# Reordering the first and last experts of the MoE phase across Pool, ScalarE, TensorE and VectorE, with a plain first scatter

A Trainium2 kernel in raw Bass, reviewed for correctness before it was run.

## The reference

~~~python
import numpy as np
import jax
import jax.numpy as jnp
def _softmax(x, axis=-1):
    return jax.nn.softmax(x, axis=axis)
def _gelu(x):
    return jax.nn.gelu(x, approximate=True)
def _silu(x):
    return jax.nn.silu(x)
def _sigmoid(x):
    return jax.nn.sigmoid(x)
def _layernorm(x, axis=-1, eps=1e-05):
    m = jnp.mean(x, axis=axis, keepdims=True)
    v = jnp.var(x, axis=axis, keepdims=True)
    return (x - m) / jnp.sqrt(v + eps)
def _scatter_add(tgt, idx, src, axis=0):
    return tgt.at[idx].add(src)
def _segment_sum(src, seg, n):
    return jax.ops.segment_sum(src, seg, n)
kernel_name = 'mk_metaformer_d1_conv_nchw512_r4_dc0041'
def setup_inputs(seed: int=0):
    np.random.seed(seed)
    _w = jnp.asarray
    def _rec_inputs():
        import jax
        import jax.numpy as jnp
        _gk = jax.random.key(seed)
        x = -0.0002091 + 1 * jax.random.normal(jax.random.fold_in(_gk, 1), (16, 128, 28, 28), jnp.float32)
        return x
    x = _rec_inputs()
    def _L0_conv_setup():
        import jax, jax.numpy as jnp
        import numpy as np
        from jax import lax
        EPS = 1e-05
        DW_THRESH = 4.0
        PW_THRESH = 0.001
        C_IN = 128
        C_OUT = 128
        def _bn(x, g, b, m, v):
            inv = g * lax.rsqrt(v + EPS)
            return x * inv[None, :, None, None] + (b - m * inv)[None, :, None, None]
        def _prune(x, thresh):
            amax = jnp.max(jnp.abs(x), axis=(2, 3), keepdims=True)
            return jnp.where(amax < thresh, jnp.zeros_like(x), x)
        key = jax.random.key(seed)
        ks = jax.random.split(key, 8)
        B, H, W = (16, 28, 28)
        x = jax.random.normal(ks[0], (B, C_IN, H, W), dtype=jnp.float32)
        dw_w = jax.random.normal(ks[1], (C_IN, 1, 3, 3), dtype=jnp.float32) * 0.1
        dw_b = jax.random.normal(ks[2], (C_IN,), dtype=jnp.float32) * 0.1
        bn1_g = jnp.ones((C_IN,), jnp.float32)
        bn1_b = jnp.zeros((C_IN,), jnp.float32)
        bn1_m = jnp.zeros((C_IN,), jnp.float32)
        bn1_v = jnp.ones((C_IN,), jnp.float32)
        pw_w = jax.random.normal(ks[3], (C_OUT, C_IN, 1, 1), dtype=jnp.float32) * 0.05
        pw_b = jax.random.normal(ks[4], (C_OUT,), dtype=jnp.float32) * 0.1
        bn2_g = jnp.ones((C_OUT,), jnp.float32)
        bn2_b = jnp.zeros((C_OUT,), jnp.float32)
        bn2_m = jnp.zeros((C_OUT,), jnp.float32)
        bn2_v = jnp.ones((C_OUT,), jnp.float32)
        return dict(x=x, dw_w=dw_w, dw_b=dw_b, bn1_g=bn1_g, bn1_b=bn1_b, bn1_m=bn1_m, bn1_v=bn1_v, pw_w=pw_w, pw_b=pw_b, bn2_g=bn2_g, bn2_b=bn2_b, bn2_m=bn2_m, bn2_v=bn2_v)
    _L0_conv_all = _L0_conv_setup()
    _L0_conv_in = {k: v for k, v in _L0_conv_all.items() if k in ('dw_w', 'dw_b', 'bn1_g', 'bn1_b', 'bn1_m', 'bn1_v', 'pw_w', 'pw_b', 'bn2_g', 'bn2_b', 'bn2_m', 'bn2_v')}
    del _L0_conv_all
    def _L0_ffn_setup():
        import jax, jax.numpy as jnp
        import numpy as np
        B, T, D = (4, 2048, 128)
        E, F, CAP = (8, 512, 1024)
        key = jax.random.key(seed)
        ks = jax.random.split(key, 6)
        s = 0.02
        return {'x': jax.random.normal(ks[0], (B, T, D), dtype=jnp.float32), 'Wr': jax.random.normal(ks[1], (D, E), dtype=jnp.float32) * s, 'W1': jax.random.normal(ks[2], (E, D, F), dtype=jnp.float32) * s, 'b1': jax.random.normal(ks[3], (E, F), dtype=jnp.float32) * s, 'W2': jax.random.normal(ks[4], (E, F, D), dtype=jnp.float32) * s, 'b2': jax.random.normal(ks[5], (E, D), dtype=jnp.float32) * s}
    _L0_ffn_all = _L0_ffn_setup()
    _L0_ffn_in = {k: v for k, v in _L0_ffn_all.items() if k in ('Wr', 'W1', 'b1', 'W2', 'b2')}
    del _L0_ffn_all
    return {'x': x, 'L0_conv_dw_w': _L0_conv_in['dw_w'], 'L0_conv_dw_b': _L0_conv_in['dw_b'], 'L0_conv_bn1_g': _L0_conv_in['bn1_g'], 'L0_conv_bn1_b': _L0_conv_in['bn1_b'], 'L0_conv_bn1_m': _L0_conv_in['bn1_m'], 'L0_conv_bn1_v': _L0_conv_in['bn1_v'], 'L0_conv_pw_w': _L0_conv_in['pw_w'], 'L0_conv_pw_b': _L0_conv_in['pw_b'], 'L0_conv_bn2_g': _L0_conv_in['bn2_g'], 'L0_conv_bn2_b': _L0_conv_in['bn2_b'], 'L0_conv_bn2_m': _L0_conv_in['bn2_m'], 'L0_conv_bn2_v': _L0_conv_in['bn2_v'], 'L0_ffn_Wr': _L0_ffn_in['Wr'], 'L0_ffn_W1': _L0_ffn_in['W1'], 'L0_ffn_b1': _L0_ffn_in['b1'], 'L0_ffn_W2': _L0_ffn_in['W2'], 'L0_ffn_b2': _L0_ffn_in['b2']}
def reference(x, L0_conv_dw_w, L0_conv_dw_b, L0_conv_bn1_g, L0_conv_bn1_b, L0_conv_bn1_m, L0_conv_bn1_v, L0_conv_pw_w, L0_conv_pw_b, L0_conv_bn2_g, L0_conv_bn2_b, L0_conv_bn2_m, L0_conv_bn2_v, L0_ffn_Wr, L0_ffn_W1, L0_ffn_b1, L0_ffn_W2, L0_ffn_b2):
    import jax
    import jax.numpy as jnp
    def _L0_conv_ref(x, dw_w, dw_b, bn1_g, bn1_b, bn1_m, bn1_v, pw_w, pw_b, bn2_g, bn2_b, bn2_m, bn2_v):
        import jax, jax.numpy as jnp
        import numpy as np
        from jax import lax
        EPS = 1e-05
        DW_THRESH = 4.0
        PW_THRESH = 0.001
        C_IN = 128
        C_OUT = 128
        def _bn(x, g, b, m, v):
            inv = g * lax.rsqrt(v + EPS)
            return x * inv[None, :, None, None] + (b - m * inv)[None, :, None, None]
        def _prune(x, thresh):
            amax = jnp.max(jnp.abs(x), axis=(2, 3), keepdims=True)
            return jnp.where(amax < thresh, jnp.zeros_like(x), x)
        dn = ('NCHW', 'OIHW', 'NCHW')
        h = lax.conv_general_dilated(x, dw_w, window_strides=(1, 1), padding=((1, 1), (1, 1)), feature_group_count=C_IN, dimension_numbers=dn)
        h = h + dw_b[None, :, None, None]
        h = jax.nn.relu(_bn(h, bn1_g, bn1_b, bn1_m, bn1_v))
        h = _prune(h, DW_THRESH)
        h = lax.conv_general_dilated(h, pw_w, window_strides=(1, 1), padding=((0, 0), (0, 0)), dimension_numbers=dn)
        h = h + pw_b[None, :, None, None]
        h = jax.nn.relu(_bn(h, bn2_g, bn2_b, bn2_m, bn2_v))
        h = _prune(h, PW_THRESH)
        return h
    def _L0_ffn_ref(x, Wr, W1, b1, W2, b2):
        import jax, jax.numpy as jnp
        import numpy as np
        B, T, D = (4, 2048, 128)
        E, F, CAP = (8, 512, 1024)
        Bb, Tt, Dd = x.shape
        N = Bb * Tt
        C = min(CAP, N)
        x_flat = x.reshape(N, Dd)
        logits = x_flat @ Wr
        probs = jax.nn.softmax(logits, axis=0)
        vals, idx = jax.lax.top_k(probs.T, C)
        selected = x_flat[idx]
        h = jax.nn.gelu(jnp.einsum('ecd,edf->ecf', selected, W1) + b1[:, None, :], approximate=False)
        out_e = jnp.einsum('ecf,efd->ecd', h, W2) + b2[:, None, :]
        weighted = vals[..., None] * out_e
        output = jnp.zeros_like(x_flat).at[idx.reshape(-1)].add(weighted.reshape(-1, Dd))
        return output.reshape(Bb, Tt, Dd)
    def _gn(v, G=32, eps=1e-05):
        B_, C_, H_, W_ = v.shape
        g = v.reshape(B_, G, C_ // G, H_, W_)
        m = jnp.mean(g, axis=(2, 3, 4), keepdims=True)
        s = jnp.var(g, axis=(2, 3, 4), keepdims=True)
        return ((g - m) / jnp.sqrt(s + eps)).reshape(v.shape)
    def _ln_c(v, eps=1e-06):
        m = jnp.mean(v, axis=1, keepdims=True)
        s = jnp.var(v, axis=1, keepdims=True)
        return (v - m) / jnp.sqrt(s + eps)
    def _ln_t(v, eps=1e-05):
        m = jnp.mean(v, axis=-1, keepdims=True)
        s = jnp.var(v, axis=-1, keepdims=True)
        return (v - m) / jnp.sqrt(s + eps)
    def _to_tokens(v):
        B_, C_, H_, W_ = v.shape
        return v.reshape(B_, C_, H_ * W_).transpose(0, 2, 1)
    def _from_tokens(t, like):
        B_, C_, H_, W_ = like.shape
        return t.transpose(0, 2, 1).reshape(B_, C_, H_, W_)
    x = x + _L0_conv_ref(_ln_c(x), L0_conv_dw_w, L0_conv_dw_b, L0_conv_bn1_g, L0_conv_bn1_b, L0_conv_bn1_m, L0_conv_bn1_v, L0_conv_pw_w, L0_conv_pw_b, L0_conv_bn2_g, L0_conv_bn2_b, L0_conv_bn2_m, L0_conv_bn2_v)
    t = _to_tokens(x)
    t = t + _L0_ffn_ref(_ln_t(t), L0_ffn_Wr, L0_ffn_W1, L0_ffn_b1, L0_ffn_W2, L0_ffn_b2)
    x = _from_tokens(t, x)
    return x
_drawn_inputs = setup_inputs
def setup_inputs(seed=0):
    import zlib
    import numpy as np
    out = dict(_drawn_inputs(seed))
    spreads = {'L0_conv_bn1_g': (1.0, 0.2),
     'L0_conv_bn1_b': (0.0, 0.1),
     'L0_conv_bn1_m': (0.0, 0.1),
     'L0_conv_bn1_v': (1.0, 0.2),
     'L0_conv_bn2_g': (1.0, 0.6),
     'L0_conv_bn2_b': (0.0, 0.1),
     'L0_conv_bn2_m': (0.0, 0.1),
     'L0_conv_bn2_v': (1.0, 0.6)}
    factors = {'L0_ffn_Wr': 64.0,
     'L0_ffn_W1': 64.0,
     'L0_ffn_b1': 64.0,
     'L0_ffn_W2': 64.0,
     'L0_ffn_b2': 64.0}
    for name, (base, spread) in spreads.items():
        noise = np.random.default_rng([zlib.crc32(name.encode()), seed]).standard_normal(out[name].shape)
        drawn = base * np.exp(spread * noise) if base else spread * noise
        out[name] = jnp.asarray(drawn.astype(out[name].dtype))
    for name, factor in factors.items():
        out[name] = (out[name] * factor).astype(out[name].dtype)
    return out
~~~

## The kernel before

This version passed the check below.

Parts that the change does not touch are left out, as marked.

~~~python
from contextlib import ExitStack
import concourse.bass as bass
from concourse import mybir
ALU = mybir.AluOpType
ACT = mybir.ActivationFunctionType
AX_X = mybir.AxisListType.X
F32 = mybir.dt.float32
F16 = mybir.dt.float16
I32 = mybir.dt.int32
U32 = mybir.dt.uint32
ds = bass.ds
B, C, H, W = 16, 128, 28, 28
HW = H * W
P = 112
TPI = HW // P
TILES = B * TPI
N = B * HW
E, F, CAP = 8, 512, 1024
SB = CAP // 128
FT = F // 128
ROW = C + E
HALF = HW // 2
LINES = H // 2
PW = W + 2
HS = CAP // 2
DW_THRESH, PW_THRESH = 4.0, 0.001
BN_EPS, LN_C_EPS, LN_T_EPS = 1e-5, 1e-6, 1e-5
BANK_TILES = (range(4), range(4, TPI))
PE_TAPS = 4
TAPS = [(dy, dx) for dy in range(3) for dx in range(3)]
DVE_TAPS = len(TAPS) - PE_TAPS
LOOP_FIRST, LOOP_END, LAST_PAIR = 3, B // 2 - 1, B // 2 + 3
ROUNDS = 16
OFFSET = HW / 2
LIMIT = float(CAP - B * OFFSET)
UNROLL = 5
ENDS = 4
# ... lines 38 to 47 left out
def image(pair, u, lag):
# ... lines 49 to 51 left out
    return active, img, o % 2, use
def since(number, first):
    return not isinstance(number, int) or number >= first
def build(nc, x, dw_w, dw_b, bn1_g, bn1_b, bn1_m, bn1_v, pw_w, pw_b, bn2_g, bn2_b, bn2_m, bn2_v,
# ... lines 56 to 60 left out
    with ExitStack() as ctx:
        def sb(name, shape, dt=F32):
            return ctx.enter_context(nc.sbuf_tensor(name, shape, dt))
        def sem(name):
            return ctx.enter_context(nc.semaphore(name))
        def pair_of(name):
            return [sem(f"{name}{q}") for q in range(2)]
        rows_dram = nc.dram_tensor("token_rows", (N, ROW), F32).ap()
        y_dram = nc.dram_tensor("moe_sum", (N, C), F32).ap()
        rows_t = rows_dram.rearrange("(p i t) c -> p i t c", p=P, t=TPI)
        y_t = y_dram.rearrange("(p i t) c -> p i t c", p=P, t=TPI)
        psA, psB, psC, psD = (ctx.enter_context(nc.psum_tensor(f"ps{n}", [128, 2, 512], F32)) for n in "ABCD")
# ... lines 73 to 210 left out
        s_inv1, s_inv3, s_tapn, s_sdi, s_pd, s_odd, s_sgn = (sem(n) for n in (
            "ln_inverse", "row_inverse", "inner_taps", "search_inner", "slot_count", "odd_dist_ready", "signs_summed"))
        s_pool, s_act = sem("pool_past_waits"), sem("act_past_waits")
        ctx.enter_context(nc.allow_low_precision(reason="a partition's counts are whole numbers up to HW: fp16 holds them exactly"))
        block = ctx.enter_context(nc.Block())
        PM = 9
        @block.sync
        def _(sp):
# ... lines 219 to 250 left out
            def load_w(e, q):
                sp.dma_start(w1[:, q:q + 1, :], w1_d[:, ds(e, 1), :]).then_inc(s_w1[q], 16)
                sp.dma_start(w2[:, q, :].rearrange("p (t d) -> p t d", d=C),
                             w2_d[:, ds(e, 1), :, :].rearrange("p e t d -> p (e t) d")).then_inc(s_w2[q], 16)
            for q in range(2):
                load_w(q, q)
            with sp.Fori(0, E // 2 - 1) as pair:
                for q in range(2):
                    sp.wait_ge(s_l2, pair * 4 + 2 * q + 2)
                    load_w(pair * 2 + (q + 2), q)
            sp.wait_ge(s_sca[0], 16 * SB * E // 2)
            sp.wait_ge(s_sca[1], 16 * SB * E // 2)
            def load_y(img, k):
                sp.dma_start(y_in[k].rearrange("p (t c) -> p t c", c=C),
# ... lines 265 to 276 left out
        def _(pool):
            nc.gpsimd.memset(ident[:, :], 0.0)
            nc.gpsimd.memset(eps_c[:, :], LN_C_EPS)
            nc.gpsimd.memset(eps_t[:, :], LN_T_EPS).then_inc(s_cz, 1)
            pool.wait_ge(s_cz, 1)
            nc.gpsimd.affine_select(out=ident[:, :], in_=ident[:, :], compare_op=ALU.not_equal, fill=1.0,
                                    base=0, pattern=[[-1, 128]], channel_multiplier=1).then_inc(s_ident, 1)
            nc.gpsimd.memset(avg[:, :], 1.0 / C).then_inc(s_avg, 1)
            nc.gpsimd.memset(ones[:, :], 1.0)
            nc.gpsimd.memset(limits[:, 0:1], -DW_THRESH)
            nc.gpsimd.memset(limits[:, 1:2], -PW_THRESH)
            nc.gpsimd.memset(cnt[:, 0:3], -OFFSET)
            nc.gpsimd.memset(cnt[:, 3:4], 0.0)
            nc.gpsimd.memset(sign_sum[:, :], 0.0)
            nc.gpsimd.memset(prefix[:, :], 0)
            nc.gpsimd.memset(x_pad[:, :, :], 0.0)
            nc.gpsimd.memset(zero_rows[:, :], 0.0)
            nc.gpsimd.iota(tile_row[:, :], pattern=[[1, TPI], [TPI, B]], base=0, channel_multiplier=0,
                           allow_small_or_imprecise_dtypes=True)
            nc.gpsimd.iota(part_i[:, 0:1], pattern=[[0, 1]], base=0, channel_multiplier=1)
            nc.gpsimd.iota(mod_i[:, :], pattern=[[-1, 128]], base=128, channel_multiplier=1)
            nc.gpsimd.iota(one_bit[:, :], pattern=[[1, 2]], base=0, channel_multiplier=0)
            nc.gpsimd.iota(round_bits[:, :], pattern=[[1, 4]], base=0, channel_multiplier=0)
            nc.gpsimd.iota(slot_row[:, :], pattern=[[1, CAP]], base=0, channel_multiplier=0,
                           allow_small_or_imprecise_dtypes=True)
            nc.gpsimd.iota(slot_col[:, :], pattern=[[128, SB]], base=0, channel_multiplier=1,
                           allow_small_or_imprecise_dtypes=True).then_inc(s_const, 1)
            def gather(e, q, use):
                for b in range(SB):
                    if b % 4 == 0:
                        pool.wait_ge(s_idx, e * 2 + (b // 4 + 1))
                        pool.sem_inc(s_pool, 1)
                    nc.gpsimd.indirect_dma_start(
                        out=picked[:, q, b, :], out_offset=None, in_=rows_dram,
                        in_offset=bass.IndirectOffsetOnAxis(ap=gather_idx[:, q, b:b + 1], axis=0),
                    ).then_inc(s_gat[b // 4][q], 16)
            def scatter(e, q, use):
                pool.wait_ge(s_si, e + 1)
                if q == 1 or since(e, 1):
                    pool.wait_ge(s_sca[1 - q], (use + q) * (16 * SB))
                for b in range(SB):
                    if b % 4 == 0:
                        pool.wait_ge(s_yr, e * 2 + (b // 4 + 1))
                        pool.sem_inc(s_pool, 1)
                    nc.gpsimd.indirect_dma_start(
                        out=y_dram, out_offset=bass.IndirectOffsetOnAxis(ap=scatter_idx[:, q, b:b + 1], axis=0),
                        in_=y_rows[:, q, b, :], in_offset=None, compute_op=ALU.add,
                    ).then_inc(s_sca[q], 16)
            for q in range(2):
                pool.wait_ge(s_rows[q], 16 * B // 2)
            pool.wait_ge(s_yz, 16 * B)
            for q in range(2):
                gather(q, q, 0)
            def gather_next(e, q):
                pool.wait_ge(s_pt, e * 2 + 2)
                pool.wait_ge(s_ge, e + 1)
                gather(e + 2, q, None)
            for q in range(2):
                gather_next(q, q)
                scatter(q, q, 0)
            with pool.Fori(1, E // 2 - 1) as pair:
                for q in range(2):
                    gather_next(pair * 2 + q, q)
                    scatter(pair * 2 + q, q, pair)
            for q in range(2):
                scatter(E - 2 + q, q, E // 2 - 1)
        @block.scalar
        def _(act):
            act.dma_start(pw_raw[:, :], pw_w.rearrange("o c h w -> o (c h w)")).then_inc(s_w, 16)
            act.dma_start(wr_raw[:, :], Wr).then_inc(s_w, 16)
            act.dma_start(b1_raw[:, :], b1.rearrange("e (t f) -> (e t) f", f=128)).then_inc(s_w, 16)
            act.dma_start(b2_raw[:, :], b2).then_inc(s_w, 16)
            def step(pair, u):
                on2, img2, q2, _ = image(pair, u, 2)
                on3, img3, q3, _ = image(pair, u, 3)
                on5, img5, q5, use5 = image(pair, u, 5)
                on, img, q, use = image(pair, u, 0)
                def norm_rows():
                    act.wait_ge(s_sc3, img5 + 1)
                    if since(img5, 2):
                        act.wait_ge(s_rows[q5], use5 * 16)
                    for t in range(TPI):
# ... lines 359 to 361 left out
                def second_activation():
                    if since(img3, 2):
                        act.wait_ge(s_x1, img3 - 1)
                    for h in range(2):
# ... lines 366 to 457 left out
            act.wait_ge(s_odd, 1)
            with act.Fori(0, (ROUNDS - 1) // UNROLL) as turn:
                for k in range(UNROLL):
                    count_signs(turn * UNROLL + k)
            def take_turned(e, h):
                act.wait_ge(s_pt, e * 2 + h + 1)
                nc.scalar.activation(picked_T[:, h * HS:(h + 1) * HS], psA[:, h, :], ACT.Copy).then_inc(s_ptc, 1)
            def gate_exps(e, q, use):
                for h in range(2):
                    act.wait_ge(s_gat[h][q], use * (8 * SB) + 8 * SB)
                if since(e, 1):
                    act.wait_ge(s_gt, e)
                act.sem_inc(s_act, 1)
                nc.scalar.activation(gate_e[:, :], picked[:, q, :, ds(C + e, 1)].rearrange("s b a -> s (b a)"),
                                     ACT.Exp, bias=neg_max[:, ds(e, 1)]).then_inc(s_ge, 1)
            def load_gelu():
                nc.scalar.activation(warm[:, :], eps_c[:, :], ACT.Gelu)
            def gelus(e, h):
                for f in range(FT):
                    act.wait_ge(s_l1, e * (2 * FT) + (h * FT + f + 1))
                    act.sem_inc(s_act, 1)
                    nc.scalar.activation(hid[:, f, h * HS:(h + 1) * HS], hidden_bank[f], ACT.Gelu,
                                         bias=b1_T[:, ds(e * FT + f, 1)]).then_inc(s_gelu, 1)
            def expert(e, q, use, another):
                for h in range(2):
                    if isinstance(e, int) and e == 0:
                        take_turned(e, h)
                    gelus(e, h)
                if isinstance(e, int) and e == 0:
                    gate_exps(e, q, use)
                if another:
                    for h in range(2):
                        take_turned(e + 1, h)
                    gate_exps(e + 1, 1 - q, use + q)
                    load_gelu()
            load_gelu()
            act.wait_ge(s_sd, 9)
            for q in range(2):
                expert(q, q, 0, True)
            with act.Fori(1, E // 2 - 1) as pair:
                for q in range(2):
                    expert(pair * 2 + q, q, pair, True)
            for q in range(2):
                expert(E - 2 + q, q, E // 2 - 1, q == 0)
            with act.Fori(0, B // ENDS) as turn:
                for k in range(ENDS):
                    act.wait_ge(s_fa, turn * ENDS + k + 1)
                    act.dma_start(out_d[:, ds(turn * ENDS + k, 1), :], o_img[k]).then_inc(s_fo[k], 16)
        @block.tensor
        def _(pe):
            pe.wait_ge(s_ident, 1)
            def turn_weights():
                pe.wait_ge(s_avg, 1)
                pe.wait_ge(s_w, 64)
                nc.tensor.transpose(psB[:, 0, 0:128], pw_raw[:, :], ident[:, :])
                nc.tensor.transpose(psB[:, 0, 128:128 + E * FT], b1_raw[:, :], ident[0:E * FT, 0:E * FT])
                nc.tensor.transpose(psB[:, 0, 256:256 + E], b2_raw[:, :], ident[0:E, 0:E])
                nc.tensor.matmul(psB[:, 0, 384:384 + E], avg[:, :], wr_raw[:, :], start=True, stop=True).then_inc(s_wps, 1)
            def conv_half(img, q, h):
                if since(img, 1):
# ... lines 518 to 525 left out
            def step(pair, u):
# ... lines 527 to 544 left out
                if on3:
# ... lines 546 to 550 left out
                    for h in range(2):
                        nc.tensor.matmul(psB[:, h, 0:HALF], pw_masked[:, q, :], act1[:, q, h * HALF:(h + 1) * HALF],
                                         start=True, stop=True).then_inc(s_pw, 1)
                on, img, q, use = image(pair, u, 4)
                if on:
# ... lines 556 to 597 left out
            pe.wait_ge(s_sd, 1)
            nc.tensor.transpose(psB[0:1, 0, 0:128], bmax[:, 0:1], ident[:, :]).then_inc(s_sp, 1)
            pe.wait_ge(s_sd, 2)
            nc.tensor.transpose(psB[:, 0, 128:129], mrow[:, 2, :], ident[0:1, 0:1]).then_inc(s_sp, 1)
            pe.wait_ge(s_n3, B - 1)
            by_expert = logits[:, :].rearrange("p (k e) -> p e k", e=E)
# ... lines 604 to 607 left out
            pe.wait_ge(s_se, 1)
            nc.tensor.matmul(psB[:, 1, 0:1], same_expert[:, :], zsum[:, :], start=True, stop=True).then_inc(s_sp, 1)
            def totals(r, signed):
                if signed:
# ... lines 612 to 615 left out
                nc.tensor.matmul(psA[:, 0, 0:columns], same16[:, :], cnt[:, 0:columns], start=not signed, stop=True)\
                    .then_inc(s_tot, 1)
            with pe.Fori(0, (ROUNDS - 1) // UNROLL) as turn:
                for k in range(UNROLL):
                    totals(turn * UNROLL + k, True)
            totals(ROUNDS - 1, False)
            totals(ROUNDS, False)
            pe.wait_ge(s_sd, 7)
            for n in range(4):
                ins = nc.tensor.transpose(psB[:, 0, n * 128:(n + 1) * 128], tcol[:, n:n + 1].to_broadcast([128, 128]), ident[:, :])
            ins.then_inc(s_sp, 1)
            def ties(e):
                pe.wait_ge(s_pm, e * PM + 3)
                nc.tensor.matmul(psD[0:P, 0, 120:121], before[:, :], s_eqr[:, P - 1:P], start=True, stop=True).then_inc(s_tie1, 1)
            def slots_before(e):
                pe.wait_ge(s_pm, e * PM + 7)
                nc.tensor.matmul(psD[0:P, 0, 121:122], before[:, :], s_rank[:, P - 1:P], start=True, stop=True).then_inc(s_cex, 1)
            def slot_ranks(e):
                pe.wait_ge(s_own, e + 1)
                for b in range(SB):
                    ins = nc.tensor.matmul(psD[:, b // 4, (b % 4) * 128:(b % 4) * 128 + P + 1], s_in[:, b * 128:(b + 1) * 128],
                                           s_abs[:, :], start=True, stop=True)
                    if b % 4 == 3:
                        ins.then_inc(s_g, 1)
            def turn_picked(e, q, use, h):
                if since(e, 2):
                    pe.wait_ge(s_yr, e * 2 - 2)
                pe.wait_ge(s_gat[h][q], use * (8 * SB) + 8 * SB)
                for b in range(4):
                    ins = nc.tensor.transpose(psA[:, h, b * 128:(b + 1) * 128], picked[:, q, h * 4 + b, 0:C], ident[:, :])
                ins.then_inc(s_pt, 1)
            pe.wait_ge(s_ltc, 2)
            for e in range(2):
                if e:
                    pe.wait_ge(s_idx, e * 2)
                ties(e)
                slots_before(e)
                if e:
                    turn_picked(0, 0, 0, 0)
                slot_ranks(e)
            def hidden(e, q, h, after):
                pe.wait_ge(s_ptc, e * 2 + h + 1)
                for f in range(FT):
                    if h == 1:
                        pe.wait_ge(s_gelu, e * (2 * FT) + f + 1)
                    elif since(e, 1):
                        if f < 2:
                            pe.wait_ge(s_gelu, e * (2 * FT) + f - 3)
                        else:
                            pe.wait_ge(s_yb, e * 4 + 2 * f - 6)
                    nc.tensor.matmul(hidden_bank[f], w1[:, q, f * 128:(f + 1) * 128], picked_T[:, h * HS:(h + 1) * HS],
                                     start=True, stop=True).then_inc(s_l1, 1)
                    if f in after:
                        after[f](e + 2)
            def down(e, q, h):
                pe.wait_ge(s_gelu, e * (2 * FT) + (FT + 3 + h))
                for f in range(FT):
                    ins = nc.tensor.matmul(psC[:, h, :], w2[:, q, f * C:(f + 1) * C], hid[:, f, h * HS:(h + 1) * HS],
                                           start=(f == 0), stop=(f == FT - 1))
                ins.then_inc(s_l2, 1)
            def back(e, h, another):
                if another:
                    pe.wait_ge(s_ptc, e * 2 + h + 3)
                for b in range(4):
                    if b % 2 == 0:
                        pe.wait_ge(s_yb, e * 4 + (2 * h + b // 2 + 1))
                    ins = nc.tensor.transpose(psA[:, h, b * 128:(b + 1) * 128], y_T[:, h * HS + b * 128:h * HS + (b + 1) * 128], ident[:, :])
                ins.then_inc(s_bt, 1)
            def first_ties(e):
                pe.wait_ge(s_idx, e * 2)
                ties(e)
            def expert(e, q, use, ahead, another):
                pe.wait_ge(s_w1[q], use * 16 + 16)
                for h in range(2):
                    if isinstance(e, int) and e == 0 and h == 1:
                        turn_picked(e, q, use, h)
                    slot_work = ({2: first_ties}, {0: slots_before, 3: slot_ranks})[h] if ahead else {}
                    hidden(e, q, h, slot_work)
                if another:
                    for h in range(2):
                        turn_picked(e + 1, 1 - q, use + q, h)
                pe.wait_ge(s_w2[q], use * 16 + 16)
                if another:
                    down(e, q, 0)
                    down(e, q, 1)
                    back(e, 0, another)
                    back(e, 1, another)
                else:
                    for h in range(2):
                        down(e, q, h)
                        back(e, h, another)
            for q in range(2):
                expert(q, q, 0, True, True)
            with pe.Fori(1, E // 2 - 1) as pair:
                for q in range(2):
                    expert(pair * 2 + q, q, pair, True, True)
            for q in range(2):
                expert(E - 2 + q, q, E // 2 - 1, False, q == 0)
            pe.wait_ge(s_gelu, E * 2 * FT)
            pe.wait_ge(s_idx, E * 2)
            pe.wait_ge(s_yr, 2 * E)
            pe.wait_ge(s_yb, 4 * E)
            def turn_back(img, k, turn):
                pe.wait_ge(s_yl[k], turn * 16 + 16)
                if since(img, ENDS):
                    pe.wait_ge(s_fa, img - (ENDS - 1))
                for t in range(TPI):
                    ins = nc.tensor.transpose(end_regions[k][:, t // 4, (t % 4) * P:(t % 4 + 1) * P],
                                              y_in[k][:, t * C:(t + 1) * C], ident[0:P, 0:P])
                ins.then_inc(s_ft, 1)
            for k in range(ENDS):
                turn_back(k, k, 0)
            with pe.Fori(1, B // ENDS) as turn:
                for k in range(ENDS):
                    turn_back(turn * ENDS + k, k, turn)
        @block.vector
        def _(dve):
# ... lines 733 to 738 left out
            def moments_a(st, sm, s_math, img):
                dve.wait_ge(s_math, img * 3 + 1)
                nc.vector.tensor_tensor(sm[:, 1, :], st[:, :, 1], st[:, :, 4], ALU.subtract)
                nc.vector.tensor_tensor(sm[:, 2, :], st[:, :, 2], st[:, :, 5], ALU.add)
                nc.vector.tensor_tensor(sm[:, 0, :], st[:, :, 1], st[:, :, 4], ALU.add).then_inc(s_math, 1)
            def moments_b(sm, s_math, img):
                dve.wait_ge(s_math, img * 3 + 2)
                nc.vector.scalar_tensor_tensor(sm[:, 1, :], sm[:, 1, :], C / 4.0, sm[:, 1, :], ALU.mult, ALU.mult)\
                    .then_inc(s_math, 1)
            def moments_c(sm, s_math, s_mom, img):
                dve.wait_ge(s_math, img * 3 + 3)
                nc.vector.tensor_tensor(sm[:, 3, :], sm[:, 1, :], sm[:, 2, :], ALU.add).then_inc(s_mom, 1)
            def inverse(sm, s_std, s_inv, img):
                dve.wait_ge(s_std, img + 1)
                nc.vector.reciprocal(sm[:, 5, :], sm[:, 4, :]).then_inc(s_inv, 1)
            def shift(sm, s_inv, s_sc, img):
                dve.wait_ge(s_inv, img + 1)
                nc.vector.scalar_tensor_tensor(sm[:, 6, :], sm[:, 0, :], -0.5, sm[:, 5, :], ALU.mult, ALU.mult)\
                    .then_inc(s_sc, 1)
            def tap(q, n, h, first):
                dy, dx = TAPS[PE_TAPS + n]
                y0, lines = (h * LINES, LINES) if first else (0, H)
# ... lines 761 to 764 left out
            def first_tap(img, q, h):
                dve.wait_ge(s_conv, img * 2 + h + 1)
                if since(img, 2):
                    dve.wait_ge(s_h1, img - 1)
                tap(q, 0, h, True).then_inc(s_taken, 1)
            def later_tap(img, q, n):
                if n == 1:
                    dve.wait_ge(s_taken, img * 2 + 2)
                else:
                    dve.wait_ge(s_tapn, img * (DVE_TAPS - 2) + n - 1)
                tap(q, n, 0, False).then_inc(s_tapn if n < DVE_TAPS - 1 else s_tap, 1)
            pv = prm[:, 0:8].rearrange("c (n k) -> c k n", k=4)
            def setup_first():
                dve.wait_ge(s_prm, 16 * 11)
                nc.vector.tensor_scalar(fold[:, 0:2], pv[:, 3, :], BN_EPS, None, ALU.add).then_inc(s_bnv, 1)
                nc.vector.tensor_tensor(fold[:, 6:8], prm[:, 8:10], pv[:, 2, :], ALU.subtract).then_inc(s_tiny, 1)
            def setup_rest():
# ... lines 782 to 790 left out
                for n in range(PE_TAPS):
                    nc.vector.tensor_scalar(tap_diag[:, n, :], ident[:, :], taps_w[:, n:n + 1], None, ALU.mult)
                nc.vector.tensor_scalar(mod_i[:, :], mod_i[:, :], E - 1, None, ALU.bitwise_and).then_inc(s_tiny, 1)
                nc.vector.tensor_scalar(round_bits[:, :], round_bits[:, :], 29, None, ALU.logical_shift_left)
                nc.vector.tensor_scalar(part_i[:, 1:2], part_i[:, 0:1], B - 1, None, ALU.bitwise_and)
                nc.vector.tensor_scalar(part_i[:, 2:3], part_i[:, 0:1], 4, None, ALU.logical_shift_right).then_inc(s_tiny, 1)
                dve.wait_ge(s_tiny, 6)
                nc.vector.scalar_tensor_tensor(tile_col[:, :], part_i[:, 1:2], float(TPI), part_i[:, 2:3], ALU.mult, ALU.add)\
# ... lines 799 to 808 left out
            def step(pair, u):
# ... lines 810 to 815 left out
                def keep_first():
                    dve.wait_ge(s_sg1, img3 + 1)
                    nc.vector.tensor_scalar(keep1[:, 1:2], keep1[:, 0:1], 0.5 - HW, None, ALU.is_gt).then_inc(s_kp1, 1)
                def mask_weights():
                    dve.wait_ge(s_kp1, img3 + 1)
                    if since(img3, 2):
                        dve.wait_ge(s_pw, img3 * 2 - 2)
                    if isinstance(img3, int) and img3 == 0:
                        dve.wait_ge(s_wsb, 1)
                    nc.vector.tensor_scalar(pw_masked[:, q3, :], pw_T[:, :], keep1[:, 1:2], None, ALU.mult).then_inc(s_wm, 1)
                if on0:
                    stats(ln_tiles, ln_st, s_m1, img0, s_t1)
# ... lines 828 to 873 left out
                if on3:
                    dve.wait_ge(s_sg2, img3 + 1)
                    nc.vector.tensor_scalar(keep2[:, 1:2], keep2[:, 0:1], 0.5 - HW, None, ALU.is_gt).then_inc(s_kp2, 1)
                    dve.wait_ge(s_kp2, img3 + 1)
                    dve.wait_ge(s_xres[q3], use3 * 16 + 16)
# ... lines 879 to 881 left out
                    nc.vector.scalar_tensor_tensor(x1[:, q3, :], act2[:, q3, :], keep2[:, 1:2], x_res[:, q3, :],
                                                   ALU.mult, ALU.add).then_inc(s_x1, 1)
                if on4:
                    stats(row_region(img4), row_st, s_m3, img4, s_t3)
# ... lines 886 to 910 left out
            dve.wait_ge(s_sd, 3)
            nc.vector.tensor_scalar(odd_dist[:, :], dist[:, :].bitcast(I32), 1, None, ALU.bitwise_or).then_inc(s_odd, 1)
            def count(column, value, n, offset):
                return nc.vector.tensor_scalar(junk[:, column, 0:n], dist[:, 0:n], value.bitcast(F32), -offset, ALU.is_lt, ALU.add,
                                               accum_out=cnt[:, column:column + 1])
            def search_round(r, last):
                if last:
                    nc.vector.tensor_scalar(cand[:, 0:2], one_bit[:, :], prefix[:, :], None, ALU.bitwise_or).then_inc(s_cand, 1)
                else:
                    nc.vector.tensor_scalar(cand[:, :], round_bits[:, :], prefix[:, :], None, ALU.bitwise_or).then_inc(s_cand, 1)
                dve.wait_ge(s_cand, r * 3 + 1)
                ins = count(1, cand[:, 1:2], HW, OFFSET)
# ... lines 923 to 943 left out
            dve.wait_ge(s_tot, ROUNDS + 1)
            nc.vector.tensor_scalar(tcol[:, 1:2], psA[:, 0, 1:2], -1.0, LIMIT, ALU.mult, ALU.add).then_inc(s_sd, 1)
            dve.wait_ge(s_sp, 5)
            nc.vector.tensor_copy(bc[:, :, :], psB[:, 0, :].rearrange("p (n k) -> p n k", n=4)[:, :, 0:E]).then_inc(s_sd, 1)
            dve.wait_ge(s_sd, 8)
            nc.vector.tensor_scalar(neg_max[:, :], bc[:, 2, :], -1.0, None, ALU.mult).then_inc(s_sd, 1)
            dve.wait_ge(s_ltc, 2)
            def col(n, e):
                return bc[0:P, n, ds(e, 1)]
            def slots_a(e):
                nc.vector.tensor_scalar(s_d[:, :], logits_T[:, ds(e * P, P)], col(2, e), -1.0, ALU.subtract, ALU.mult)\
                    .then_inc(s_pm, 1)
                dve.wait_ge(s_pm, e * PM + 1)
                nc.vector.tensor_scalar(s_eq[:, :], s_d[:, :], col(0, e), None, ALU.is_equal).then_inc(s_pm, 1)
                nc.vector.tensor_scalar(s_lt[:, :], s_d[:, :], col(0, e), None, ALU.is_lt)
                dve.wait_ge(s_pm, e * PM + 2)
                nc.vector.tensor_tensor_scan(s_eqr[:, :], ones[0:P, 0:P], s_eq[:, :], 0.0, ALU.mult, ALU.add).then_inc(s_pm, 1)
            def slots_b(e):
                dve.wait_ge(s_tie1, e + 1)
                nc.vector.tensor_tensor(s_lim[:, :], col(1, e), psD[0:P, 0, 120:121], ALU.subtract).then_inc(s_pm, 1)
# ... lines 964 to 966 left out
                dve.wait_ge(s_pm, e * PM + 5)
                nc.vector.tensor_tensor(s_sel[:, :], s_tie[:, :], s_lt[:, :], ALU.add).then_inc(s_pm, 1)
                dve.wait_ge(s_pm, e * PM + 6)
                nc.vector.tensor_tensor_scan(s_rank[:, :], ones[0:P, 0:P], s_sel[:, :], 0.0, ALU.mult, ALU.add).then_inc(s_pm, 1)
            def slots_c(e):
                dve.wait_ge(s_cex, e + 1)
                nc.vector.tensor_copy(s_edge[:, 0:1], psD[0:P, 0, 121:122])
                nc.vector.tensor_tensor(s_edge[:, 1:2], s_rank[:, P - 1:P], psD[0:P, 0, 121:122], ALU.add).then_inc(s_pm, 1)
                dve.wait_ge(s_pm, e * PM + 8)
                nc.vector.tensor_scalar(s_abs[:, 0:P], s_rank[:, :], s_edge[:, 0:1], None, ALU.add)
                nc.vector.tensor_scalar(s_from[:, :], slot_row[:, :], s_edge[:, 0:1], None, ALU.is_ge)
                nc.vector.tensor_scalar(s_to[:, :], slot_row[:, :], s_edge[:, 1:2], None, ALU.is_lt).then_inc(s_pm, 1)
                dve.wait_ge(s_pm, e * PM + 9)
                nc.vector.tensor_tensor(s_in[:, :], s_from[:, :], s_to[:, :], ALU.mult).then_inc(s_own, 1)
            def slots_d(e, q, last_use):
                ranks = psD[:, :, :].rearrange("p a (b k) -> p (a b) k", k=128)
                if last_use is not None:
                    for h in range(2):
                        dve.wait_ge(s_gat[h][q], last_use * (8 * SB))
                for h in range(2):
                    blocks = slice(4 * h, 4 * h + 4)
                    dve.wait_ge(s_g, e * 2 + h + 1)
                    nc.vector.tensor_tensor(s_cmp[:, blocks, :], ranks[:, blocks, 0:P],
                                            slot_col[:, blocks].unsqueeze(2).to_broadcast([128, 4, P]), ALU.is_le).then_inc(s_pd, 1)
                    dve.wait_ge(s_pd, e * 4 + 2 * h + 1)
                    nc.vector.reduce_sum(s_p[:, blocks], s_cmp[:, blocks, :], AX_X).then_inc(s_pd, 1)
                    dve.wait_ge(s_pd, e * 4 + 2 * h + 2)
                    nc.vector.scalar_tensor_tensor(gather_idx[:, q, blocks], s_p[:, blocks], float(TILES), ranks[:, blocks, P],
                                                   ALU.mult, ALU.add).then_inc(s_idx, 1)
            for e in range(2):
                slots_a(e)
                slots_b(e)
                slots_c(e)
                slots_d(e, e, None)
            def bias_out(e, h):
                dve.wait_ge(s_l2, e * 2 + h + 1)
                if since(e, 1):
                    dve.wait_ge(s_bt, e * 2 - 1 + h)
                for part in range(2):
                    lo = part * HS // 2
                    nc.vector.tensor_scalar(y_T[:, h * HS + lo:h * HS + lo + HS // 2], psC[:, h, lo:lo + HS // 2],
                                            b2_T[:, ds(e, 1)], None, ALU.add).then_inc(s_yb, 1)
            def weigh(e, q, use, h):
                dve.wait_ge(s_gt, e + 1)
                dve.wait_ge(s_bt, e * 2 + h + 1)
                if since(e, 2):
                    dve.wait_ge(s_sca[q], use * (16 * SB))
                nc.vector.tensor_tensor(y_rows[:, q, 4 * h:4 * h + 4, :], psA[:, h, :].rearrange("s (b d) -> s b d", d=C),
                                        gate[:, 4 * h:4 * h + 4].unsqueeze(2).to_broadcast([128, 4, C]), ALU.mult).then_inc(s_yr, 1)
            def expert(e, q, use, ahead, last=False):
                if ahead:
                    slots_a(e + 2)
                    slots_b(e + 2)
                    slots_c(e + 2)
                if since(e, 2):
                    dve.wait_ge(s_sca[q], use * (16 * SB))
                nc.vector.tensor_copy(scatter_idx[:, q, :], gather_idx[:, q, :]).then_inc(s_si, 1)
                if ahead:
                    dve.wait_ge(s_si, e + 1)
                    slots_d(e + 2, q, use + 1)
                dve.wait_ge(s_ge, e + 1)
                if since(e, 1):
                    dve.wait_ge(s_yr, e * 2)
                nc.vector.tensor_scalar(gate[:, :], gate_e[:, :], bc[:, 3, ds(e, 1)], None, ALU.mult).then_inc(s_gt, 1)
                bias_out(e, 0)
                if last:
                    weigh(e, q, use, 0)
                bias_out(e, 1)
                if not last:
                    weigh(e, q, use, 0)
                weigh(e, q, use, 1)
            for q in range(2):
                expert(q, q, 0, True)
            with dve.Fori(1, E // 2 - 1) as pair:
                for q in range(2):
                    expert(pair * 2 + q, q, pair, True)
            for q in range(2):
                expert(E - 2 + q, q, E // 2 - 1, False, q == 1)
            for q in range(2):
                dve.wait_ge(s_x1c[q], 16 * B // 2)
            def add_up(img, k, turn):
                dve.wait_ge(s_ft, img + 1)
                if since(img, ENDS):
                    dve.wait_ge(s_fo[k], turn * 16)
                for a, (lo, n) in enumerate(((0, 4 * P), (4 * P, 3 * P))):
                    ins = nc.vector.tensor_tensor(o_img[k][:, 0, lo:lo + n], end_regions[k][:, a, 0:n],
                                                  x1_all[:, ds(img * HW + lo, n)], ALU.add)
                ins.then_inc(s_fa, 1)
            for k in range(ENDS):
                add_up(k, k, 0)
            with dve.Fori(1, B // ENDS) as turn:
                for k in range(ENDS):
                    add_up(turn * ENDS + k, k, turn)
_INS = ['x', 'L0_conv_dw_w', 'L0_conv_dw_b', 'L0_conv_bn1_g', 'L0_conv_bn1_b', 'L0_conv_bn1_m', 'L0_conv_bn1_v',
        'L0_conv_pw_w', 'L0_conv_pw_b', 'L0_conv_bn2_g', 'L0_conv_bn2_b', 'L0_conv_bn2_m', 'L0_conv_bn2_v',
        'L0_ffn_Wr', 'L0_ffn_W1', 'L0_ffn_b1', 'L0_ffn_W2', 'L0_ffn_b2']
_OUTS = [((B, C, H, W), 'float32')]
def kernel(**inputs):
    import numpy as _np
    import concourse.bacc as _bacc
    from concourse import mybir as _mybir
    from concourse.bass_utils import run_bass_kernel_spmd as _run
    nc = _bacc.Bacc("TRN2", target_bir_lowering=False, num_devices=1)
    arrays, args = {}, []
    for name in _INS:
        a = _np.ascontiguousarray(inputs[name])
        arrays[f"in_{name}_dram"] = a
        args.append(nc.dram_tensor(f"in_{name}_dram", a.shape, _mybir.dt.from_np(a.dtype), kind="ExternalInput").ap())
    for i, (shape, dtype) in enumerate(_OUTS):
        dt = _mybir.dt.from_np(_np.dtype(dtype))
        args.append(nc.dram_tensor(f"out_{i}_dram", shape, dt, kind="ExternalOutput").ap())
# ... lines 1078 to 1082 left out
~~~

## The change

The change shortens the start and the tail of the expert phase. Expert 0's first half goes through its down projection as soon as its four gelus are done, with its sums placed in the psA half that is free by then, and slot selection for expert 2 moves ahead of expert 0's arithmetic. At the end, gathers are issued by half, expert 5's scatter goes out between the two halves of expert 7's gather, and experts 6 and 7 are weighed half by half so that scatters start sooner. The first scatter writes plainly over the zeroed sum instead of accumulating.

~~~diff
--- before.py
+++ after.py
@@ -300,45 +300,57 @@
             nc.gpsimd.iota(slot_row[:, :], pattern=[[1, CAP]], base=0, channel_multiplier=0,
                            allow_small_or_imprecise_dtypes=True)
             nc.gpsimd.iota(slot_col[:, :], pattern=[[128, SB]], base=0, channel_multiplier=1,
                            allow_small_or_imprecise_dtypes=True).then_inc(s_const, 1)
-            def gather(e, q, use):
-                for b in range(SB):
-                    if b % 4 == 0:
-                        pool.wait_ge(s_idx, e * 2 + (b // 4 + 1))
-                        pool.sem_inc(s_pool, 1)
+            def gather(e, q, half):
+                pool.wait_ge(s_idx, e * 2 + (half + 1))
+                pool.sem_inc(s_pool, 1)
+                for b in range(4 * half, 4 * half + 4):
                     nc.gpsimd.indirect_dma_start(
                         out=picked[:, q, b, :], out_offset=None, in_=rows_dram,
                         in_offset=bass.IndirectOffsetOnAxis(ap=gather_idx[:, q, b:b + 1], axis=0),
-                    ).then_inc(s_gat[b // 4][q], 16)
+                    ).then_inc(s_gat[half][q], 16)
             def scatter(e, q, use):
                 pool.wait_ge(s_si, e + 1)
                 if q == 1 or since(e, 1):
                     pool.wait_ge(s_sca[1 - q], (use + q) * (16 * SB))
                 for b in range(SB):
                     if b % 4 == 0:
                         pool.wait_ge(s_yr, e * 2 + (b // 4 + 1))
                         pool.sem_inc(s_pool, 1)
-                    nc.gpsimd.indirect_dma_start(
-                        out=y_dram, out_offset=bass.IndirectOffsetOnAxis(ap=scatter_idx[:, q, b:b + 1], axis=0),
-                        in_=y_rows[:, q, b, :], in_offset=None, compute_op=ALU.add,
-                    ).then_inc(s_sca[q], 16)
+                    at = bass.IndirectOffsetOnAxis(ap=scatter_idx[:, q, b:b + 1], axis=0)
+                    if isinstance(e, int) and e == 0:
+                        nc.gpsimd.indirect_dma_start(out=y_dram, out_offset=at, in_=y_rows[:, q, b, :],
+                                                     in_offset=None).then_inc(s_sca[q], 16)
+                    else:
+                        nc.gpsimd.indirect_dma_start(out=y_dram, out_offset=at, in_=y_rows[:, q, b, :],
+                                                     in_offset=None, compute_op=ALU.add).then_inc(s_sca[q], 16)
             for q in range(2):
                 pool.wait_ge(s_rows[q], 16 * B // 2)
             pool.wait_ge(s_yz, 16 * B)
             for q in range(2):
                 gather(q, q, 0)
-            def gather_next(e, q):
+                gather(q, q, 1)
+            def turned(e):
                 pool.wait_ge(s_pt, e * 2 + 2)
                 pool.wait_ge(s_ge, e + 1)
-                gather(e + 2, q, None)
+            def gather_next(e, q):
+                turned(e)
+                gather(e + 2, q, 0)
+                gather(e + 2, q, 1)
             for q in range(2):
                 gather_next(q, q)
                 scatter(q, q, 0)
-            with pool.Fori(1, E // 2 - 1) as pair:
+            with pool.Fori(1, E // 2 - 2) as pair:
                 for q in range(2):
                     gather_next(pair * 2 + q, q)
                     scatter(pair * 2 + q, q, pair)
+            gather_next(E - 4, 0)
+            scatter(E - 4, 0, E // 2 - 2)
+            turned(E - 3)
+            gather(E - 1, 1, 0)
+            scatter(E - 3, 1, E // 2 - 2)
+            gather(E - 1, 1, 1)
             for q in range(2):
                 scatter(E - 2 + q, q, E // 2 - 1)
         @block.scalar
         def _(act):
@@ -478,14 +490,18 @@
                     act.sem_inc(s_act, 1)
                     nc.scalar.activation(hid[:, f, h * HS:(h + 1) * HS], hidden_bank[f], ACT.Gelu,
                                          bias=b1_T[:, ds(e * FT + f, 1)]).then_inc(s_gelu, 1)
             def expert(e, q, use, another):
-                for h in range(2):
-                    if isinstance(e, int) and e == 0:
-                        take_turned(e, h)
-                    gelus(e, h)
                 if isinstance(e, int) and e == 0:
+                    take_turned(e, 0)
+                    gelus(e, 0)
+                    take_turned(e, 1)
                     gate_exps(e, q, use)
+                    load_gelu()
+                    gelus(e, 1)
+                else:
+                    for h in range(2):
+                        gelus(e, h)
                 if another:
                     for h in range(2):
                         take_turned(e + 1, h)
                     gate_exps(e + 1, 1 - q, use + q)
@@ -637,9 +653,11 @@
                                            s_abs[:, :], start=True, stop=True)
                     if b % 4 == 3:
                         ins.then_inc(s_g, 1)
             def turn_picked(e, q, use, h):
-                if since(e, 2):
+                if isinstance(e, int) and e in (1, E - 1):
+                    pe.wait_ge(s_yr, e * 2)
+                elif since(e, 2):
                     pe.wait_ge(s_yr, e * 2 - 2)
                 pe.wait_ge(s_gat[h][q], use * (8 * SB) + 8 * SB)
                 for b in range(4):
                     ins = nc.tensor.transpose(psA[:, h, b * 128:(b + 1) * 128], picked[:, q, h * 4 + b, 0:C], ident[:, :])
@@ -649,14 +667,12 @@
                 if e:
                     pe.wait_ge(s_idx, e * 2)
                 ties(e)
                 slots_before(e)
-                if e:
-                    turn_picked(0, 0, 0, 0)
                 slot_ranks(e)
-            def hidden(e, q, h, after):
+            def hidden(e, q, h, after, some=range(FT)):
                 pe.wait_ge(s_ptc, e * 2 + h + 1)
-                for f in range(FT):
+                for f in some:
                     if h == 1:
                         pe.wait_ge(s_gelu, e * (2 * FT) + f + 1)
                     elif since(e, 1):
                         if f < 2:
@@ -667,11 +683,12 @@
                                      start=True, stop=True).then_inc(s_l1, 1)
                     if f in after:
                         after[f](e + 2)
             def down(e, q, h):
-                pe.wait_ge(s_gelu, e * (2 * FT) + (FT + 3 + h))
+                first = isinstance(e, int) and e == 0 and h == 0
+                pe.wait_ge(s_gelu, FT if first else e * (2 * FT) + (FT + 3 + h))
                 for f in range(FT):
-                    ins = nc.tensor.matmul(psC[:, h, :], w2[:, q, f * C:(f + 1) * C], hid[:, f, h * HS:(h + 1) * HS],
+                    ins = nc.tensor.matmul((psA if first else psC)[:, h, :], w2[:, q, f * C:(f + 1) * C], hid[:, f, h * HS:(h + 1) * HS],
                                            start=(f == 0), stop=(f == FT - 1))
                 ins.then_inc(s_l2, 1)
             def back(e, h, another):
                 if another:
@@ -683,30 +700,48 @@
                 ins.then_inc(s_bt, 1)
             def first_ties(e):
                 pe.wait_ge(s_idx, e * 2)
                 ties(e)
+            def first_expert():
+                pe.wait_ge(s_idx, 4)
+                ties(2)
+                turn_picked(0, 0, 0, 0)
+                pe.wait_ge(s_w1[0], 16)
+                hidden(0, 0, 0, {0: slots_before, 2: slot_ranks})
+                turn_picked(0, 0, 0, 1)
+                hidden(0, 0, 1, {}, range(2))
+                pe.wait_ge(s_w2[0], 16)
+                down(0, 0, 0)
+                hidden(0, 0, 1, {}, range(2, FT))
+                back(0, 0, False)
+                down(0, 0, 1)
+                back(0, 1, False)
+                for h in range(2):
+                    turn_picked(1, 1, 0, h)
             def expert(e, q, use, ahead, another):
                 pe.wait_ge(s_w1[q], use * 16 + 16)
                 for h in range(2):
-                    if isinstance(e, int) and e == 0 and h == 1:
-                        turn_picked(e, q, use, h)
                     slot_work = ({2: first_ties}, {0: slots_before, 3: slot_ranks})[h] if ahead else {}
                     hidden(e, q, h, slot_work)
-                if another:
+                late = isinstance(e, int) and e == E - 2
+                if another and not late:
                     for h in range(2):
                         turn_picked(e + 1, 1 - q, use + q, h)
                 pe.wait_ge(s_w2[q], use * 16 + 16)
-                if another:
+                if another and not late:
                     down(e, q, 0)
                     down(e, q, 1)
                     back(e, 0, another)
                     back(e, 1, another)
                 else:
                     for h in range(2):
                         down(e, q, h)
-                        back(e, h, another)
-            for q in range(2):
-                expert(q, q, 0, True, True)
+                        back(e, h, False)
+                if late:
+                    for h in range(2):
+                        turn_picked(e + 1, 1 - q, use + q, h)
+            first_expert()
+            expert(1, 1, 0, True, True)
             with pe.Fori(1, E // 2 - 1) as pair:
                 for q in range(2):
                     expert(pair * 2 + q, q, pair, True, True)
             for q in range(2):
@@ -997,52 +1032,60 @@
                 slots_a(e)
                 slots_b(e)
                 slots_c(e)
                 slots_d(e, e, None)
+            nc.vector.tensor_copy(scatter_idx[:, 0, :], gather_idx[:, 0, :]).then_inc(s_si, 1)
+            slots_a(2)
+            slots_b(2)
+            slots_c(2)
+            dve.wait_ge(s_si, 1)
+            slots_d(2, 0, 1)
             def bias_out(e, h):
                 dve.wait_ge(s_l2, e * 2 + h + 1)
+                sums = psA if isinstance(e, int) and e == 0 and h == 0 else psC
                 if since(e, 1):
                     dve.wait_ge(s_bt, e * 2 - 1 + h)
                 for part in range(2):
                     lo = part * HS // 2
-                    nc.vector.tensor_scalar(y_T[:, h * HS + lo:h * HS + lo + HS // 2], psC[:, h, lo:lo + HS // 2],
+                    nc.vector.tensor_scalar(y_T[:, h * HS + lo:h * HS + lo + HS // 2], sums[:, h, lo:lo + HS // 2],
                                             b2_T[:, ds(e, 1)], None, ALU.add).then_inc(s_yb, 1)
             def weigh(e, q, use, h):
                 dve.wait_ge(s_gt, e + 1)
                 dve.wait_ge(s_bt, e * 2 + h + 1)
                 if since(e, 2):
                     dve.wait_ge(s_sca[q], use * (16 * SB))
                 nc.vector.tensor_tensor(y_rows[:, q, 4 * h:4 * h + 4, :], psA[:, h, :].rearrange("s (b d) -> s b d", d=C),
                                         gate[:, 4 * h:4 * h + 4].unsqueeze(2).to_broadcast([128, 4, C]), ALU.mult).then_inc(s_yr, 1)
-            def expert(e, q, use, ahead, last=False):
+            def expert(e, q, use, ahead, by_halves=False):
                 if ahead:
                     slots_a(e + 2)
                     slots_b(e + 2)
                     slots_c(e + 2)
                 if since(e, 2):
                     dve.wait_ge(s_sca[q], use * (16 * SB))
-                nc.vector.tensor_copy(scatter_idx[:, q, :], gather_idx[:, q, :]).then_inc(s_si, 1)
+                if since(e, 1):
+                    nc.vector.tensor_copy(scatter_idx[:, q, :], gather_idx[:, q, :]).then_inc(s_si, 1)
                 if ahead:
                     dve.wait_ge(s_si, e + 1)
                     slots_d(e + 2, q, use + 1)
                 dve.wait_ge(s_ge, e + 1)
                 if since(e, 1):
                     dve.wait_ge(s_yr, e * 2)
                 nc.vector.tensor_scalar(gate[:, :], gate_e[:, :], bc[:, 3, ds(e, 1)], None, ALU.mult).then_inc(s_gt, 1)
                 bias_out(e, 0)
-                if last:
+                if by_halves:
                     weigh(e, q, use, 0)
                 bias_out(e, 1)
-                if not last:
+                if not by_halves:
                     weigh(e, q, use, 0)
                 weigh(e, q, use, 1)
-            for q in range(2):
-                expert(q, q, 0, True)
+            expert(0, 0, 0, False, True)
+            expert(1, 1, 0, True)
             with dve.Fori(1, E // 2 - 1) as pair:
                 for q in range(2):
                     expert(pair * 2 + q, q, pair, True)
             for q in range(2):
-                expert(E - 2 + q, q, E // 2 - 1, False, q == 1)
+                expert(E - 2 + q, q, E // 2 - 1, False, True)
             for q in range(2):
                 dve.wait_ge(s_x1c[q], 16 * B // 2)
             def add_up(img, k, turn):
                 dve.wait_ge(s_ft, img + 1)
~~~

## The check

The check is the build for the chip, then a run in the instruction-level simulator with its race detector on. The run must end, and the outputs must be finite and agree with the reference within bounds. The ways it can end:

A. it passes
B. a data race: two accesses to the same memory (SBUF, PSUM or DRAM) that nothing orders, a PSUM bank conflict among them
C. a semaphore race: a wait that different increments can meet, or an increment or clear that is not ordered with a wait and can change what the wait sees
D. deadlock or hang: instructions wait on each other for ever, whether the build finds the cycle, the simulator stops, or the run times out
E. NaN or inf turns up in an output or on the way
F. wrong values: finite, but they differ from the reference by more than the check allows
G. a read of memory that was never written or still holds another tile's data, or an access out of bounds
H. the build refuses the kernel: no space, an operand or instruction that the hardware rules do not allow, or a check of the builder such as low-precision accumulation
I. the chip stops the program with an error

## The review, before the run

**Least trusted: psA half 0 in expert 0.**
- `down(0,0,0)` now writes `psA[:, 0, :]`, and `bias_out(0, 0)` reads it through `sums = psA`. It reads in two parts, columns 0:256 and then 256:512, each ending in `.then_inc(s_yb, 1)`.
- `back(0, 0, False)` transposes into the same `psA[:, h, b * 128:...]`. Its wait, `pe.wait_ge(s_yb, e * 4 + (2 * h + b // 2 + 1))`, is s_yb ≥ 1 for b = 0 and 1.
- So once part 0 is done, TensorE may write columns 0:256 while VectorE still reads columns 256:512. A `[128, 2, 512]` fp32 tensor gives each half one 2 KiB bank, so this is one bank and the same partitions.
- For every other (e, h) the sums come from psC and `back` writes psA. The two-part wait was safe there because the banks differ.
- Nothing else orders the pair. Between `down(0,0,0)` and `back(0,0)`, TensorE runs only `hidden(0,0,1)` f=2,3, which wait on s_gelu ≥ 3 and 4. Those come from ScalarE and say nothing about part 1.
- The two hidden matmuls may often outlast both reads in time, but that is not an order. The Trainium skill's PSUM page says a TensorE write beside a VectorE read in one bank and quadrant collides even at disjoint columns, and that PSUM must be guarded by bank. Waiting for s_yb ≥ 2 before b = 0 would close it.

**Other PSUM uses: safe.**
- `down(0,0,0)` over the turned rows: `hidden(0,0,0)` already waited s_ptc ≥ 1.
- `hidden(1)` f=2 into psC half 0: s_yb ≥ 2 no longer covers the gelu read there. `down(0,0,1)` waited s_gelu ≥ 8 earlier on TensorE.
- `turn_picked(1)` waits s_yr ≥ 2 and `turn_picked(7)` waits s_yr ≥ 14, so both weighs are past.
- `back(6,0,False)` after `weigh(5,0)`: s_yb ≥ 25 comes later in VectorE order than weigh(5), and VectorE waits s_yr ≥ 12 before gate 6.
- psD: `ties(2)` waits s_idx ≥ 4, so all rank reads of expert 1 are done. slots_d reads one bank per s_g step.

**Semaphore counts: safe.**
- s_gat[half][q] gains 64 per expert and half. Expert 7 waits 3·64+64 = 256, its fourth use.
- s_si is 1 from the early copy and then one per expert from e = 1, so `e + 1` still holds.
- s_l1, s_l2, s_bt and s_yb keep their (e, h) order in `first_expert`.
- Pool: `Fori(1, 2)` covers experts 2 and 3, and experts 4 and 5 are unrolled. scatter(4) waits s_sca[1] ≥ 256, and scatter(5) waits s_sca[0] ≥ 384. Every scatter appears once.

**Deadlock: none found.**
- `slots_before(2)` needs s_pm ≥ 25 and `slot_ranks(2)` needs s_own ≥ 3. VectorE reaches both before expert 0 and needs only s_tie1 and s_cex from TensorE.
- ScalarE does take_turned(0,1), then the exps, then gelus(0,1). TensorE turns half 1 before it needs those.
- gather(7, half 1) follows scatter(5), which needs s_yr ≥ 12 and scatter(4). `turn_picked(7)` comes after back(6), so there is no cycle.

**SBUF reuse: safe.**
- `slots_d(2)` overwrites gather_idx[:,0] after s_si ≥ 1 and after s_gat ≥ 64 for both halves.
- picked[:,1] is overwritten after `turned(5)`.
- w1 and w2 reloads wait s_l2 ≥ 2, after the last hidden(0).
- hid halves are disjoint between `down(0,0,0)` and gelus(0,1).

**Numerics.**
- Expert 0's rows are unique, y_dram is zeroed under s_yz, and scatter(1) waits for scatter 0's 128. A plain write therefore equals the add.
- The eight plain writes are unordered among themselves but hit different rows. This is a smaller doubt of the same kind.

Chances: A 0.24, B 0.66, C 0.02, D 0.02, E 0.01, F 0.02, G 0.01, H 0.01, I 0.01

Forecast: B

## The result

The version failed with a data race.

~~~text
PsumBankConflict: PSUM bank conflict (core 0): PE WRITE(psA) and the earlier DVE READ(psA) both use PSUM bank 0, partitions 0-31, and nothing orders them: the earlier instruction is DVE instruction #835 and engine PE is only synchronized with DVE instructions through #834. Two engines may not access one 2048-byte PSUM bank within the same 32-partition quadrant at the same time, reads included and whether or not their bytes overlap (here partitions 0-127 on DVE and 0-127 on PE): the bank is one single-ported RAM per partition and the hardware does not arbitrate. On trn2 the NEFF runs to completion and NRT reports TRAINIUM_NC_ERROR_TYPE_PSUM_COLLISION (NRT_EXEC_COMPLETED_WITH_ERR, code 1004), a colliding read can return corrupted data and a colliding Activation or DVE write is mostly dropped; measured for every pairing of a PE write, an Activation read or write and a DVE read or write in one block, clean across quadrants and across banks. Order the two with a semaphore wait, or put them on different banks. (neuron-cc's scheduler fences such pairs, in a pass concourse does not run; Tile serializes the accesses to each PSUM bank.)
Prior Instruction I-4235 : DVE TensorScalarPtr out=[dt.float32@y_T_set+256:[[1024, 128], [1, 256]]] in=[dt.float32@psA_set+256:[[1024, 128], [1, 256]], dt.float32@b2_T_set:[[8, 128], [1, 1]]] op0=AluOpType.add reverse0=False op1=AluOpType.bypass reverse1=False apply_transpose=False is_tensor_scalar_addr=False is_scalar_tensor_tensor=False is_tensor_tensor_scan=False negate_second_output=False  update:S[out_biased]++1
Current Instruction I-2522 :  PE Matmult wait:S[out_biased]>=1 out=[dt.float32@psA_set:[[1024, 128], [1, 128]]] in=[dt.float32@ident_set:[[128, 128], [1, 128]], dt.float32@y_T_set:[[1024, 128], [1, 128]]] start_tensor_calc=True stop_tensor_calc=True is_transpose=True tile_size=(128, 128) tile_position=(0, 0) 
  Fi
~~~

## The repair

A later version passed the same check. Against the failing version:

~~~diff
--- before.py
+++ after.py
@@ -687,21 +687,22 @@
                 first = isinstance(e, int) and e == 0 and h == 0
                 pe.wait_ge(s_gelu, FT if first else e * (2 * FT) + (FT + 3 + h))
                 for f in range(FT):
                     ins = nc.tensor.matmul((psA if first else psC)[:, h, :], w2[:, q, f * C:(f + 1) * C], hid[:, f, h * HS:(h + 1) * HS],
                                            start=(f == 0), stop=(f == FT - 1))
                 ins.then_inc(s_l2, 1)
             def back(e, h, another):
                 if another:
                     pe.wait_ge(s_ptc, e * 2 + h + 3)
+                first = isinstance(e, int) and e == 0 and h == 0
                 for b in range(4):
                     if b % 2 == 0:
-                        pe.wait_ge(s_yb, e * 4 + (2 * h + b // 2 + 1))
+                        pe.wait_ge(s_yb, 2 if first else e * 4 + (2 * h + b // 2 + 1))
                     ins = nc.tensor.transpose(psA[:, h, b * 128:(b + 1) * 128], y_T[:, h * HS + b * 128:h * HS + (b + 1) * 128], ident[:, :])
                 ins.then_inc(s_bt, 1)
             def first_ties(e):
                 pe.wait_ge(s_idx, e * 2)
                 ties(e)
             def first_expert():
                 pe.wait_ge(s_idx, 4)
                 ties(2)
                 turn_picked(0, 0, 0, 0)
~~~

## Why

**The fault.** The change moves one sum of the down projection into another PSUM tensor. `down(0, 0, 0)` now writes `(psA if first else psC)[:, h, :]`, so its output is psA half 0. `bias_out(0, 0)` reads it there through `sums = psA`.

`back(0, 0, False)` then transposes y_T into `psA[:, h, b * 128:(b + 1) * 128]` with h = 0. That is the same half. A half is 512 fp32 columns, or 2048 bytes, which is one whole bank.

**The arithmetic.** `bias_out` works in two parts, each ending in `.then_inc(s_yb, 1)`. For e = 0, h = 0:
- part 0 reads psA columns 0:256 and raises s_yb to 1;
- part 1 reads psA columns 256:512 and raises s_yb to 2.

`back` waits on `e * 4 + (2 * h + b // 2 + 1)` when b is 0 or 2. At b = 0 that is 1, and at b = 2 it is 2. So the first transpose may start after part 0 while part 1 has yet to finish reading the bank.

The tool shows exactly this pair.
- The earlier instruction, DVE #835, reads `psA_set+256` for 256 columns and writes `y_T_set+256`, which is part 1.
- The later one is a PE transpose from `y_T_set` into `psA_set`, 128 columns from 0. It has `wait:S[out_biased]>=1`, so it is b = 0.
- PE "is only synchronized with DVE instructions through #834". This fits part 0 being #834.

**Why the wait was sound before.** It was written for y_T. Part 0 supplies the y_T columns that b = 0 and 1 read, and value 1 says they are ready. The sums were in psC then, so writing psA could not disturb part 1's read. Moving the source into the destination's bank gave the same wait a second duty: all reads of that bank must have ended. The value 1 does not carry it. Columns do not help either, because the rule goes by bank and quadrant.

No other wait orders the two. Between `down(0, 0, 0)` and `back(0, 0, False)` TensorE runs only `hidden(0, 0, 1, {}, range(2, FT))`, whose waits in the shown code are on s_ptc and s_gelu, both raised by ScalarE. `back` has `another` false there, so it takes no s_ptc wait.

**The repair.** Two lines do it. `first = isinstance(e, int) and e == 0 and h == 0` picks out the one call whose sums were placed in psA. `pe.wait_ge(s_yb, 2 if first else ...)` makes b = 0 wait for part 1. At b = 2 the value was already 2, so only the first wait changes. Every other call keeps its old value, which fits their sums being in psC.

This is a cure: a real increment, raised by the last reader of the bank, now precedes the first write. The repair contains nothing else. Since the repaired version passes, the rest of the change, including the plain first scatter, the gathers by halves and the new tail, also passed the check.

**Not settled.** The failing run stopped at this conflict. How long the added wait delays the first transposes was not measured. The definition of `hidden_bank` is not shown. The usual `down` wait of `FT + 3 + h` suggests that psC's halves also serve as hidden banks, which would explain choosing psA, but that remains inference.

## On a chip

Yes, it can do harm: the Trainium skill's PSUM page reports that a TensorE write meeting a VectorE read in one bank and quadrant raises PSUM_COLLISION (status 1004), even at disjoint columns, and that the colliding read mostly gets wrong data. Here that would be the second part of expert 0's first-half sums. Whether the two overlap in time on a given run is not shown, as no chip run is shown.

## The review in hindsight

The forecast was right, in cause, place and letter. The deciding step was evaluating the wait for the one call whose source had moved: s_yb ≥ 1 at b = 0 against two increments from `bias_out`, with reader and writer both in psA half 0. The review also gave the wait, s_yb ≥ 2, that the repair uses.

Small flaws remain. The remark that the two hidden matmuls "may often outlast both reads in time" rests on no measurement. The waits on s_gelu ≥ 3 and 4, which the review rightly set aside, are moreover already met, since `down(0, 0, 0)` waited for s_gelu ≥ 4 just before.

The line "`hidden(1)` f=2 into psC half 0" states as fact a mapping that the shown code only implies. The smaller doubt about the eight unordered plain writes came to nothing: the repaired version keeps them and passes.

## What to carry to other kernels

When an operand is moved to another PSUM tensor, list again every wait on the instructions that read it and on those of other engines that read or write its new bank. A wait that released data in parts may now also have to show that the last read of the bank is over. Count the value at which the last reader signals, and compare it with the value that the first writer waits for. Do this by bank and quadrant, since disjoint columns of one bank still conflict.
